# A change to a kernel

A Trainium2 kernel in raw Bass. Each change is traced through the code before it is run; then its result is given, and at the end why.

## The inputs

The reference program's inputs, by name, type and shape:

~~~text
x: float32 [8, 112, 1024]
ctx_4096: float32 [8, 375, 1024]
L0_attn_W_in: float32 [4096, 1024]
L0_attn_conv_w: float32 [2048, 4]
L0_attn_conv_b: float32 [2048]
L0_attn_W_x: float32 [96, 2048]
L0_attn_W_dt: float32 [2048, 64]
L0_attn_b_dt: float32 [2048]
L0_attn_A_log: float32 [2048, 16]
L0_attn_D: float32 [2048]
L0_attn_W_out: float32 [1024, 2048]
L0_ffn_router_weight: float32 [64, 1024]
L0_ffn_router_bias: float32 [64]
L0_ffn_expert_bias: float32 [64, 1024]
~~~

## The kernel

This version passes the check below. Parts that the changes do not touch are left out, as marked.

~~~python
import concourse.bass as bass
from concourse import mybir
from contextlib import ExitStack
F32 = mybir.dt.float32
F32R = mybir.dt.float32r
ALU = mybir.AluOpType
ACT = mybir.ActivationFunctionType
AX = mybir.AxisListType
B, L, H = 8, 112, 1024
DI, NS, R, KC = 2048, 16, 64, 4
SK = 375
E = 64
P = 128
G, GB = 2, 4
GT = GB * L
NI, NK = DI // P, H // P
NQ, QI = 4, 4
QD = QI * P
SSM = R + 2 * NS
SC = SK // 3
LN_EPS, RMS_EPS = 1e-5, 1e-6
LAG = 2
STEPS = NS * GB
LOG_EXP = "natural_log_exp_and_others"
def small_jobs():
    order = []
    for g in range(G):
        order += [("ssm", g), ("ssm_tokens", g), ("ssm_back", g)]
        for dq in range(NQ):
            if dq == 0:
                order += [("dt", g, 0, i) for i in range(QI)]
            else:
                order += [("y", g, dq - 1, i) for i in range(QI)]
            if dq < NQ - 1:
                order += [("dt", g, dq + 1, i) for i in range(QI)]
        order += [("y", g, NQ - 1, i) for i in range(QI)]
    return {what: n for n, what in enumerate(order)}
MISC = small_jobs()
Y_AT, DT_AT = 1, 5
def narrow(it, n):
    dq = it % NQ
# ... lines 42 to 44 left out
def last_in_bank(step):
    def bank_of(s):
        return drive_bank(s // STEPS, s % STEPS // GB, s % GB)
    return next((s for s in range(step - 1, max(step - 5, -1), -1) if bank_of(s) == bank_of(step)), None)
def job_bank(what):
    kind, i = what[0], what[-1]
    if kind == "y" and what[2] == NQ - 1:
        return i % 2
# ... lines 53 to 64 stand in the diff
        for what, parts in (("out", 2), ("xT1", 2), ("scores", 1), ("eT", 1), ("pv", 2), ("xT2", 2), ("logits", 1),
                            ("wT", 1), ("mix", 2)):
            order += [(what, b, k) for b in range(GB * g, GB * (g + 1)) for k in range(parts)]
    return order
TAIL = tail_uses()
# ... lines 70 to 76 stand in the diff
        def bank(name):
            return stack.enter_context(nc.psum_tensor(name, [P, 512], F32))
        def sem(name):
            return stack.enter_context(nc.semaphore(name))
        xs = sb("xs", [P, G, NI, GT])
        xnT = sb("xnT", [P, NK, B * L])
        c_region = sb("c_region", [P, NS * GT])
        arena = sb("arena", [P, 4 * QI * GT])
        u_region = sb("u_region", [P, 2 * QI * GT])
        gate = sb("gate", [P, QI, GT])
        tmp = sb("tmp", [P, GB * QD])
        h = sb("h", [P, 4, QI, L])
        raw = sb("raw", [P, GT])
# ... lines 90 to 99 stand in the diff
        sm = sb("sm", [L, GB, 16])
        cw = sb("cw", [P, NI, KC])
        cb = sb("cb", [P, NI])
        bdt = sb("bdt", [P, NI])
        dsk = sb("dsk", [P, NI])
        a_neg = sb("a_neg", [P, NI, NS])
        rb = sb("rb", [1, E])
        ones = sb("ones", [1, L])
        eps_ln = sb("eps_ln", [P, 1])
        c_bc = c_region[:, :].rearrange("p (n t) -> p n t", n=NS)
        w_first = arena[:, 0:4 * NK * P].rearrange("p (s n) -> p s n", s=4)
# ... lines 111 to 118 stand in the diff
        y_t = tmp[0:L, :].rearrange("p (b d) -> p b d", b=GB)
        lin = tmp[:, 0:QI * GT].rearrange("p (i t) -> p i t", i=QI)
# ... lines 121 to 134 left out
        Y = [bank(f"y{b}") for b in range(GB)]
        BB = bank("b")
        DB = [bank(f"drive{k}") for k in range(2)]
        ACC = bank("acc")
        TB = Y + [ACC, DB[1]]
# ... lines 140 to 147 stand in the diff
        mv_ready = sem("mv_ready")
        lv_ready = sem("lv_ready")
        rstd_ready = sem("rstd_ready")
        xn_ready = sem("xn_ready")
        lnT_full = sem("lnT_full")
        lnT_used = sem("lnT_used")
        wf_in = [sem(f"wf_in{s}") for s in range(4)]
        xf_full = sem("xf_full")
        conv_started = sem("conv_started")
        conv_chain = sem("conv_chain")
        raw_copied = sem("raw_copied")
        x_silu = sem("x_silu")
        w_in_sem = [sem(f"w_in{s}") for s in range(2)]
        w_used = sem("w_used")
        wdt_in = [sem(f"wdt_in{s}") for s in range(2)]
        misc_full = sem("misc_full")
        ssm_chain = sem("ssm_chain")
        ssm_rows = sem("ssm_rows")
        sq_ready = sem("sq_ready")
        ms_ready = sem("ms_ready")
# ... lines 168 to 175 stand in the diff
        soft_exp = sem("soft_exp")
        soft_done = sem("soft_done")
        dt_ready = sem("dt_ready")
# ... lines 179 to 181 left out
        b_full = sem("b_full")
        drive_done = sem("drive_done")
        scan_done = sem("scan_done")
# ... lines 185 to 187 left out
        gate_raw = sem("gate_raw")
        gate_silu = sem("gate_silu")
        y_skip = sem("y_skip")
        y_ready = sem("y_ready")
        o_cols = sem("o_cols")
# ... lines 193 to 217 left out
        def misc_read(m):
            what = list(MISC)[m]
            it = NQ * what[1] + what[2] if len(what) > 2 else 0
# ... lines 221 to 288 stand in the diff
                sp.dma_start(kT[:, b % 2, :, :], ctx_t[b, :, :, :]).then_inc(t_kT[b % 2], 16)
            def load_kv(b):
                if b >= 2:
                    sp.wait_ge(tail_full, TAIL_AT[("pv", b - 2, 1)] + 1)
                sp.dma_start(kv[:, b % 2, :, :], ctx[b, :, :].rearrange("(c p) n -> p c n", p=SC))\
# ... lines 294 to 303 stand in the diff
            sp.dma_start(rw, w_router).then_inc(const_in, 16)
            sp.dma_start(eb[0:E, :], e_bias).then_inc(const_in, 16)
# ... lines 306 to 374 left out
        def _(act):
            def norm_scale(s, count, mv, lv, rs):
                act.wait_ge(mv, count)
                act.activation(stats[:, s, 14:15], stats[:, s, 13:14], ACT.Ln, bias=eps_ln[0:L, :]).then_inc(lv, 1)
                act.wait_ge(lv, count)
                act.activation(stats[:, s, 15:16], stats[:, s, 14:15], ACT.Exp, scale=-0.5).then_inc(rs, 1)
            def conv_start(psum, i, g):
                act.activation(xs[:, g, i, :], psum[:, 0:GT], ACT.Identity,
                               bias=cb[:, i:i + 1], scale=cw[:, i, KC - 1:KC]).then_inc(conv_started, 1)
            def norm_columns(b):
                for half in range(2):
                    act.wait_ge(lnT_full, 2 * b + half + 1)
                    act.copy(xnT[:, 4 * half:4 * half + 4, b * L:(b + 1) * L],
# ... lines 388 to 408 stand in the diff
                act.copy(ssm_t[:, :], DB[0][0:SSM, 0:GT]).then_inc(ssm_rows, 1)
                act.wait_ge(ssm_chain, 7 * g + 1)
                act.activation(tok_sq, tok, ACT.Square).then_inc(sq_ready, 1)
                act.wait_ge(ms_ready, g + 1)
# ... lines 413 to 418 stand in the diff
                g, dq = it // NQ, it % NQ
                what = ("dt", g, dq, i)
# ... lines 421 to 441 stand in the diff
                a = act.activation(decay[:, state % 2, :, i, 1:L],
                                   dt[:, it % 2, i, :].rearrange("p (b t) -> p b t", b=GB)[:, :, 1:L],
# ... lines 444 to 515 stand in the diff
                    n = TAIL_AT[(what, b, half)]
# ... lines 517 to 558 left out
        def _(pe):
# ... lines 560 to 562 left out
            def norm_turn(b):
                pe.wait_ge(xn_ready, b + 1)
                if b:
                    pe.wait_ge(lnT_used, 2 * b)
# ... lines 567 to 589 stand in the diff
                    pe.wait_ge(scan_done, beside + 1)
                elif what[0] == "y" and what[-1] < 2:
                    pe.wait_ge(scan_done, NQ * (what[1] + 1) * STEPS)
# ... lines 593 to 619 stand in the diff
                    last = transpose(bank_[0:SSM, b * L:(b + 1) * L], nrm[:, g, b, :])
                last.then_inc(misc_full, 1)
            def dt_tile(it, i, beside=None):
                bank_ = small(("dt", it // NQ, it % NQ, i), beside)
                pe.wait_ge(wdt_in[it % 2], 16 * (it // 2 + 1))
                pe.matmul(bank_[:, 0:GT], lhsT=wdt[:, it % 2, i * P:(i + 1) * P], rhs=ssm_t[0:R, :],
                          start=True, stop=True).then_inc(misc_full, 1)
            def y_tile(it, i, beside=None):
                bank_ = small(("y", it // NQ, it % NQ, i), beside)
                pe.wait_ge(y_out, GB * (it + 1))
# ... lines 630 to 642 stand in the diff
                if n == 0 and it:
                    pe.wait_ge(y_out, GB * (it - 1) + b + 1)
                for i in range(QI):
# ... lines 646 to 704 stand in the diff
                                         rhs=xs[:, 1, 8 * hf + k, :], start=(hf == 0 and k == 0),
                                         stop=(hf == 1 and k == 7))
                    last.then_inc(w_used, 1)
# ... lines 708 to 790 left out
        def _(dve):
            def link(ins, chain, count):
                count[0] += 1
                ins.then_inc(chain, 1)
                dve.wait_ge(chain, count[0])
            ln_count = [0]
# ... lines 797 to 816 stand in the diff
                raw = psum[:, 0:GT].rearrange("p (b t) -> p b t", b=GB)
                for back in range(1, KC):
                    ins = dve.scalar_tensor_tensor(col[:, :, back:L], raw[:, :, 0:L - back],
# ... lines 820 to 835 stand in the diff
                link(dve.tensor_copy(tok, DB[1][0:L, 0:GB * SSM].rearrange("p (b d) -> p b d", b=GB)), ssm_chain, count)
# ... lines 837 to 844 left out
                for k, (a, z) in enumerate(parts):
                    ins = dve.tensor_tensor(nrm[:, g, :, a:z], tok[:, :, a:z],
                                            ms[:, k, :].unsqueeze(2).to_broadcast([L, GB, z - a]), ALU.mult)
# ... lines 848 to 860 stand in the diff
                g, dq = it // NQ, it % NQ
                tile = QI * dq + i
                col = xs[:, g, tile, :]
                dve.wait_ge(misc_full, MISC[("y", g, dq, i)] + 1)
                dve.scalar_tensor_tensor(col, col, dsk[:, tile:tile + 1], DB[job_bank(("y", g, dq, i))][:, 0:GT], ALU.mult, ALU.add)\
                   .then_inc(y_skip, 1)
# ... lines 867 to 892 left out
            def tap(i, back, g=1):
                if back == 1:
                    dve.wait_ge(conv_started, NI * g + i + 1)
                else:
                    dve.wait_ge(conv_chain, 3 * (NI * g + i) + back - 1)
                col = xs[:, g, i, :].rearrange("p (b t) -> p b t", b=GB)
                before = raw[:, :].rearrange("p (b t) -> p b t", b=GB)
# ... lines 900 to 910 stand in the diff
                    for n in range(NS):
                        drive(it, n, 0)
# ... lines 913 to 920 stand in the diff
                            drive(it, n, 2)
# ... lines 922 to 926 left out
                        else:
                            drive(it, n, 2)
# ... lines 929 to 938 stand in the diff
                    s = b % GB
                    dve.wait_ge(t_x[s], 16 * (g + 1))
                    for half in range(2):
# ... lines 942 to 944 left out
                        dve.tensor_tensor(part, part, TB[n % 6][0:L, :], ALU.add).then_inc(x1_added, 1)
# ... lines 946 to 1010 left out
        "w_in": tiles(a["L0_attn_W_in"], P),
        "w_out": tiles(a["L0_attn_W_out"], P),
        "w_x": tiles(a["L0_attn_W_x"], SSM),
# ... lines 1014 to 1030 left out
~~~

## The check

Each version is built for the chip and then run in the instruction-level simulator with its race detector on. The run must end, and the outputs must be finite and agree with the reference within bounds. A version can fail by a data race, a semaphore race, a deadlock, NaN or inf, wrong values, a read of memory that it has not written, or a refusal by the build. The simulator fills memory that was never written with NaN and refuses most reads of bytes that still belong to an earlier tile. The race detector takes semaphore waits and drains, with what follows from them, as order. Queue order serves between TensorE's matmuls and transposes, except in the row-tile case below; on another engine it does not order a compute instruction's write after an earlier compute instruction's read, whatever the distance. It also counts as data races, when nothing orders them, two engines on one PSUM bank and 32-partition quadrant, reads included; two matmuls from different row tiles of one tiling mode into one bank and quadrant; and two Pool instructions in which different Q7 cores both read or both write the same 16 partitions, the cores being counted from each operand's start partition. A wait on an engine's compute instruction covers its earlier compute instructions. Most reads of SBUF or PSUM bytes last written under another tensor's name are refused, padding included.

## Change 1, to the kernel above

~~~diff
--- before.py
+++ after.py
@@ -53,12 +53,29 @@
     if kind == "dt" and what[2] == 0:
         return (i + 1) % 2
     return {"ssm": 0, "ssm_tokens": 1, "ssm_back": 0}.get(kind, 1)
-def acc_before(it, j):
-    if it == 0 and j == 0:
-        return None
-    return (it - 1, 7) if j == 0 else (it, j - 1)
-def weight_use(it, j):
-    return 2 * (it // NQ + 1) + 8 * it + j
+EARLY = 4
+QUAD_JOBS = 7
+STRIDE = STEPS // QUAD_JOBS
+def group_jobs():
+    jobs = []
+    for g, kind in enumerate(("x", "out")):
+        n = EARLY
+        jobs += [(kind, g, i) for i in range(EARLY)]
+        for dq in range(NQ):
+            before = 2 if kind == "out" and dq % 2 == 0 else 3
+            quad = [(kind, g, n + i) for i in range(QUAD_JOBS - QI)]
+            gates = [("gate", g, QI * dq + i) for i in range(QI)]
+            jobs += quad[:before] + gates + quad[before:]
+            n += QUAD_JOBS - QI
+    return jobs
+JOBS = group_jobs()
+GROUP_JOBS = len(JOBS) // G
+def job_of(it, p):
+    return it // NQ * GROUP_JOBS + EARLY + it % NQ * QUAD_JOBS + p
+def x_done(it):
+    return EARLY + (it + 1) * (QUAD_JOBS - QI)
+def weight_use(m):
+    return 2 * (m // GROUP_JOBS + 1) + m
 def tail_uses():
     order = []
     for g in range(G):
@@ -70,7 +87,7 @@
 TAIL_AT = {what: n for n, what in enumerate(TAIL)}
 def decoder_layer(nc, x, ctx, ctx_t, w_in, w_out, w_x, w_dt, conv_w, conv_b, b_dt, a_log, d_skip,
                   w_router, b_router, e_bias, out):
-    c_rows = nc.dram_tensor("c_rows", (G, NS, GT), F32, kind="Internal").ap()
+    bc_rows = nc.dram_tensor("bc_rows", (G, 2 * NS, GT), F32, kind="Internal").ap()
     with ExitStack() as stack:
         def sb(name, shape, dtype=F32):
             return stack.enter_context(nc.sbuf_tensor(name, shape, dtype))
@@ -90,10 +107,8 @@
         wr = sb("wr", [P, 2, NK * P])
         wdt = sb("wdt", [R, 2, QD])
         ident = sb("ident", [P, P])
-        ident_r = sb("ident_r", [SSM, SSM], F32R)
         ssm_t = sb("ssm_t", [SSM, GT])
-        bc_hi = sb("bc_hi", [SSM, GT], F32R)
-        bc_lo = sb("bc_lo", [SSM, GT], F32R)
+        b_ring = sb("b_ring", [P, 2, GT])
         nrm = sb("nrm", [L, G, GB, SSM])
         ms = sb("ms", [L, 3, GB])
         stats = sb("stats", [L, GB, 16])
@@ -111,8 +126,8 @@
         dt = arena[:, 0:2 * QI * GT].rearrange("p (s i t) -> p s i t", s=2, i=QI)
         decay = arena[:, 2 * QI * GT:].rearrange("p (s b i t) -> p s b i t", s=2, b=GB, i=QI)
         u = u_region[:, :].rearrange("p (s i t) -> p s i t", s=2, i=QI)
-        xt0 = [c_region[0:L, s * H:(s + 1) * H] for s in range(2)]
-        xn0 = [c_region[0:L, (2 + s) * H:(3 + s) * H] for s in range(2)]
+        xt0 = [c_region[0:L, s * H:(s + 1) * H] for s in range(4)]
+        xn0 = [c_region[0:L, (4 + s) * H:(5 + s) * H] for s in range(3)]
         h_flat = h[:, :, :, :].rearrange("p s i t -> p (s i t)")
         tok = h_flat[0:L, 0:GB * SSM].rearrange("p (b d) -> p b d", b=GB)
         tok_sq = h_flat[0:L, GB * SSM:2 * GB * SSM].rearrange("p (b d) -> p b d", b=GB)
@@ -140,8 +155,7 @@
         OB = [BB, DB[0]]
         const_in = sem("const_in")
         ident_ok = sem("ident_ok")
-        ident_r_ok = sem("ident_r_ok")
-        x_in = [sem(f"x_in{s}") for s in range(2)]
+        x_in = [sem(f"x_in{s}") for s in range(4)]
         a_exp = sem("a_exp")
         a_ready = sem("a_ready")
         ln_chain = sem("ln_chain")
@@ -168,8 +182,8 @@
         ms_log = sem("ms_log")
         rs_ready = sem("rs_ready")
         nrm_ready = sem("nrm_ready")
-        bc_ready = sem("bc_ready")
-        c_stored = sem("c_stored")
+        bc_stored = sem("bc_stored")
+        b_in = [sem(f"b_in{s}") for s in range(2)]
         c_in = [sem(f"c_in{k}") for k in range(4)]
         abs_done = sem("abs_done")
         lin_done = sem("lin_done")
@@ -221,68 +235,88 @@
             return {"ssm": lambda: (ssm_rows, 2 * what[1] + 1), "ssm_tokens": lambda: (ssm_chain, 7 * what[1] + 1),
                     "ssm_back": lambda: (ssm_rows, 2 * what[1] + 2), "dt": lambda: (lin_done, QI * it + what[3] + 1),
                     "y": lambda: (y_skip, QI * it + what[3] + 1)}[what[0]]()
-        def acc_read(it, j):
-            if j >= 4:
-                return gate_raw, QI * it + j - 3
-            if it < NQ:
-                return raw_copied, QI * it + j + 1
-            return o_cols, 2 * (it - NQ) + j // 2 + 1
-        def job_source(it, j):
-            dq = it % NQ
-            if j >= 4:
-                return w_in[NI + 4 * dq + j - 4, :, :]
-            return w_in[4 * dq + j, :, :] if it < NQ else w_out[4 * dq + j, :, :]
+        def acc_read(m):
+            kind, g, i = JOBS[m]
+            if kind == "gate":
+                return gate_raw, QI * NQ * g + i + 1
+            if kind == "x":
+                return raw_copied, i + 1
+            return (o_cols, i // 2 + 1) if i % 2 else None
+        def job_source(m):
+            kind, g, i = JOBS[m]
+            return {"x": w_in[i, :, :], "gate": w_in[NI + i, :, :], "out": w_out[i, :, :]}[kind]
         block = stack.enter_context(nc.Block())
         @block.sync
         def _(sp):
             def load_x(b):
-                sp.dma_start(xt0[b % 2], x[b, :, :]).then_inc(x_in[b % 2], 16)
+                sp.dma_start(xt0[b % 4], x[b, :, :]).then_inc(x_in[b % 4], 16)
             def load_first(i):
                 sp.dma_start(w_first[:, i % 4, :], w_in[i, :, :]).then_inc(wf_in[i % 4], 16)
             def load_weights(n, source):
                 if n >= 2:
                     sp.wait_ge(w_used, n - 1)
                 sp.dma_start(wr[:, n % 2, 0:source.shape[1]], source).then_inc(w_in_sem[n % 2], 16)
+            def load_job(m):
+                load_weights(weight_use(m), job_source(m))
             def load_wdt(it):
                 if it >= 2:
                     sp.wait_ge(misc_full, MISC[("dt", (it - 2) // NQ, (it - 2) % NQ, QI - 1)] + 1)
                 dq = it % NQ
                 sp.dma_start(wdt[:, it % 2, :], w_dt[:, dq * QD:(dq + 1) * QD]).then_inc(wdt_in[it % 2], 16)
-            load_x(0)
-            load_x(1)
-            for t, src in ((cw[:, :, :], conv_w), (cb[:, :], conv_b), (bdt[:, :], b_dt), (dsk[:, :], d_skip),
-                           (a_neg[:, :, :], a_log), (rb[:, :], b_router)):
+            def load_b(state):
+                if state >= 2:
+                    sp.wait_ge(b_full, state - 1)
+                sp.dma_start(b_ring[:, state % 2, :],
+                             bc_rows[state // (NQ * NS), state % NS, :].partition_broadcast(P))\
+                  .then_inc(b_in[state % 2], 16)
+            for b in range(GB):
+                load_x(b)
+            for t, src in ((cw[:, :, :], conv_w), (cb[:, :], conv_b), (a_neg[:, :, :], a_log)):
                 sp.dma_start(t, src).then_inc(const_in, 16)
             for i in range(4):
                 load_first(i)
-            for b in range(2, B):
-                sp.wait_ge(xn_ready, b - 1)
+            for t, src in ((bdt[:, :], b_dt), (dsk[:, :], d_skip), (rb[:, :], b_router)):
+                sp.dma_start(t, src).then_inc(const_in, 16)
+            for hf in range(2):
+                load_weights(hf, w_x[hf, :, :])
+            load_wdt(0)
+            for b in range(GB, B):
+                sp.wait_ge(xn_ready, b - GB + 1)
                 load_x(b)
-                if b > GB:
-                    for i in range(4 * (b - GB), 4 * (b - GB + 1)):
-                        sp.wait_ge(xf_full, i - 3)
-                        load_first(i)
+            for i in range(4, NI):
+                sp.wait_ge(xf_full, i - 3)
+                load_first(i)
             for g in range(G):
-                for hf in range(2):
-                    load_weights(weight_use(NQ * g, 0) - 2 + hf, w_x[hf, :, :])
-                load_wdt(NQ * g)
-                load_weights(weight_use(NQ * g, 0), job_source(NQ * g, 0))
+                if g:
+                    for hf in range(2):
+                        load_weights(weight_use(GROUP_JOBS * g) - 2 + hf, w_x[hf, :, :])
+                    load_wdt(NQ * g)
+                for m in range(2):
+                    load_job(GROUP_JOBS * g + m)
                 sp.wait_ge(ssm_rows, 2 * g + 2)
-                sp.dma_start(c_rows[g, :, :], ssm_t[R + NS:SSM, :]).then_inc(c_stored, 16)
-                sp.wait_ge(c_stored, 16 * (g + 1))
+                sp.dma_start(bc_rows[g, :, :], ssm_t[R:SSM, :]).then_inc(bc_stored, 16)
+                sp.wait_ge(bc_stored, 16 * (g + 1))
+                for n in range(2):
+                    load_b(g * NQ * NS + n)
                 if g:
                     sp.wait_ge(hc_done, NQ * STEPS)
                 for k in range(4):
-                    part = c_rows[g, 4 * k:4 * k + 4, :].rearrange("n t -> (n t)")
+                    part = bc_rows[g, NS + 4 * k:NS + 4 * k + 4, :].rearrange("n t -> (n t)")
                     sp.dma_start(c_region[:, 4 * k * GT:4 * (k + 1) * GT],
                                  part.partition_broadcast(P)).then_inc(c_in[k], 16)
+                    load_job(GROUP_JOBS * g + 2 + k)
                 for dq in range(NQ):
                     it = NQ * g + dq
-                    for j in range(8):
-                        if j == 4 and dq < NQ - 1:
-                            load_wdt(it + 1)
-                        if dq or j:
-                            load_weights(weight_use(it, j), job_source(it, j))
+                    if dq < NQ - 1:
+                        load_wdt(it + 1)
+                    for n in range(NS):
+                        if dq < NQ - 1 or n < NS - 2:
+                            load_b(it * NS + n + 2)
+                        for p in range(QUAD_JOBS):
+                            if (STRIDE * p + STRIDE + 1) // GB == n and job_of(it, p) + 2 < GROUP_JOBS * (g + 1):
+                                load_job(job_of(it, p) + 2)
+                    if (STRIDE * QUAD_JOBS + 1) // GB == NS and dq < NQ - 1:
+                        load_job(job_of(it, QUAD_JOBS - 1) + 2)
             def load_kT(b):
                 if b >= 2:
                     sp.wait_ge(tail_full, TAIL_AT[("scores", b - 2, 0)] + 1)
@@ -294,10 +328,10 @@
                   .then_inc(t_kv[b % 2], 16)
             def load_rows(b):
                 sp.dma_start(xt[b % GB], x[b, :, :]).then_inc(t_x[b % GB], 16)
-            sp.wait_ge(w_used, weight_use(2 * NQ - 1, 3) + 1)
+            sp.wait_ge(w_used, weight_use(JOBS.index(("out", 1, NI - 1))) + 1)
             for b in range(GB):
                 load_rows(b)
-            n0 = weight_use(2 * NQ - 1, 7) + 1
+            n0 = weight_use(len(JOBS) - 1) + 1
             for j in range(2):
                 load_weights(n0 + j, w_out[j, :, :])
             sp.wait_ge(hc_done, 2 * NQ * STEPS)
@@ -388,21 +422,28 @@
                              Y[2 + half][:, 0:4 * L].rearrange("p (k t) -> p k t", k=4)).then_inc(lnT_used, 1)
             act.preload_act_table_set(LOG_EXP)
             act.wait_ge(ident_ok, 3)
+            norm_scale(0, 1, mv_ready, lv_ready, rstd_ready)
+            for b in range(GB):
+                if b < GB - 1:
+                    norm_scale(b + 1, b + 2, mv_ready, lv_ready, rstd_ready)
+                norm_columns(b)
             act.wait_ge(const_in, 16 * 6)
             act.activation(a_neg[:, :, :], a_neg[:, :, :], ACT.Exp).then_inc(a_exp, 1)
-            for b in range(GB):
-                norm_scale(b % 2, b + 1, mv_ready, lv_ready, rstd_ready)
-                norm_columns(b)
-            for b in range(GB, B):
-                norm_scale(b % 2, b + 1, mv_ready, lv_ready, rstd_ready)
-                for i in range(4 * (b - GB), 4 * (b - GB + 1)):
-                    act.wait_ge(xf_full, i + 1)
-                    conv_start(Y[i % 2], i, 0)
-                norm_columns(b)
+            for i in range(NI):
+                if i < GB:
+                    norm_scale(i, GB + i + 1, mv_ready, lv_ready, rstd_ready)
+                act.wait_ge(xf_full, i + 1)
+                conv_start(Y[i % 2], i, 0)
+                if i < GB:
+                    norm_columns(GB + i)
+                else:
+                    done = range(GB) if i == GB else range(i - 1, i)
+                    act.wait_ge(conv_chain, 3 * i)
+                    part = xs[:, 0, done[0]:i, :]
+                    act.activation(part, part, ACT.Silu).then_inc(x_silu, len(done))
             act.wait_ge(conv_chain, 3 * NI)
-            for dq in range(NQ):
-                part = xs[:, 0, QI * dq:QI * (dq + 1), :]
-                act.activation(part, part, ACT.Silu).then_inc(x_silu, 1)
+            part = xs[:, 0, NI - 1, :]
+            act.activation(part, part, ACT.Silu).then_inc(x_silu, 1)
             act.preload_act_table_set(LOG_EXP)
             def ssm_norm(g):
                 act.wait_ge(misc_full, MISC[("ssm", g)] + 1)
@@ -413,6 +454,7 @@
                 act.activation(ms[:, :, :], ms[:, :, :], ACT.Ln).then_inc(ms_log, 1)
                 act.wait_ge(ms_log, g + 1)
                 act.activation(ms[:, :, :], ms[:, :, :], ACT.Exp, scale=-0.5).then_inc(rs_ready, 1)
+                early(g, 0)
                 act.wait_ge(misc_full, MISC[("ssm_back", g)] + 1)
                 act.copy(ssm_t[:, :], DB[0][0:SSM, 0:GT]).then_inc(ssm_rows, 1)
             def soft_start(it, i):
@@ -421,21 +463,22 @@
                 act.wait_ge(misc_full, MISC[what] + 1)
                 act.activation(lin[:, i, :], DB[job_bank(what)][:, 0:GT], ACT.Identity,
                                bias=bdt[:, QI * dq + i:QI * dq + i + 1]).then_inc(lin_done, 1)
-            def soft_abs(it):
+            def soft_abs(it, i=slice(None), count=QI):
                 act.wait_ge(lin_done, QI * (it + 1))
                 if it >= 2:
                     act.wait_ge(u_ready, QI * (it - 1))
-                act.activation(dt[:, it % 2, :, :], lin, ACT.Abs).then_inc(abs_done, 1)
-            def soft_log(it):
-                d = dt[:, it % 2, :, :]
-                act.wait_ge(abs_done, it + 1)
-                act.activation(d, d, ACT.Exp, scale=-1.0).then_inc(soft_exp, 1)
-                act.wait_ge(soft_exp, it + 1)
-                act.activation(d, d, ACT.Ln, bias=1.0).then_inc(soft_done, 1)
+                act.activation(dt[:, it % 2, i, :], lin[:, i, :], ACT.Abs).then_inc(abs_done, count)
+            def soft_log(it, i=slice(None), first=0, count=QI):
+                d = dt[:, it % 2, i, :]
+                after = QI * it + first + count
+                act.wait_ge(abs_done, after)
+                act.activation(d, d, ACT.Exp, scale=-1.0).then_inc(soft_exp, count)
+                act.wait_ge(soft_exp, after)
+                act.activation(d, d, ACT.Ln, bias=1.0).then_inc(soft_done, count)
             def decay_tile(it, n, i):
                 state = it * NS + n
+                act.wait_ge(dt_ready, QI * it + i + 1)
                 if i == 0:
-                    act.wait_ge(dt_ready, QI * (it + 1))
                     if state >= 2:
                         act.wait_ge(scan_done, GB * (state - 1))
                 tile = QI * (it % NQ) + i
@@ -444,72 +487,100 @@
                                    ACT.Exp, scale=a_neg[:, tile, n:n + 1])
                 if i == QI - 1:
                     a.then_inc(decay_ready, 1)
+            def b_copy(state):
+                act.wait_ge(b_in[state % 2], 16 * (state // 2 + 1))
+                if state:
+                    act.wait_ge(drive_done, GB * state)
+                act.copy(BB[:, 0:GT], b_ring[:, state % 2, :]).then_inc(b_full, 1)
+            def x_silus(first, last):
+                act.wait_ge(conv_chain, 3 * (NI + last))
+                part = xs[:, 1, first:last, :]
+                act.activation(part, part, ACT.Silu).then_inc(x_silu, last - first)
             def silus(it):
                 act.wait_ge(gate_raw, QI * (it + 1))
                 act.activation(gate[:, :, :], gate[:, :, :], ACT.Silu).then_inc(gate_silu, 1)
-                if it < NQ:
-                    act.wait_ge(conv_chain, 3 * (NI + QI * (it + 1)))
-                    part = xs[:, 1, QI * it:QI * (it + 1), :]
-                    act.activation(part, part, ACT.Silu).then_inc(x_silu, 1)
+                if it < NQ - 1:
+                    x_silus(x_done(it - 1) if it else 0, x_done(it))
                 act.preload_act_table_set(LOG_EXP)
             def y_rows(it):
                 act.wait_ge(dt_ready, QI * (it + 1))
                 for b in range(GB):
                     act.wait_ge(yT_done, (it + 1) * STEPS - GB + b + 1)
                     act.copy(y_t[:, b, :], Y[b][0:L, :]).then_inc(y_out, 1)
-            def projected(it, j):
-                if it >= NQ and j in (0, 2):
+            def projected(m):
+                kind, g, i = JOBS[m]
+                if kind == "out" and i % 2 == 0:
                     return
-                act.wait_ge(w_used, weight_use(it, j) + 1)
-                if j >= 4:
+                act.wait_ge(w_used, weight_use(m) + 1)
+                if kind == "gate":
+                    it = NQ * g + i // QI
                     if it:
                         act.wait_ge(y_ready, QI * it)
-                    act.copy(gate[:, j - 4, :], ACC[:, 0:GT]).then_inc(gate_raw, 1)
-                elif it < NQ:
-                    i = QI * it + j
+                    act.copy(gate[:, i % QI, :], ACC[:, 0:GT]).then_inc(gate_raw, 1)
+                elif kind == "x":
                     act.wait_ge(conv_chain, 3 * (NI + i))
                     act.copy(raw[:, :], ACC[:, 0:GT]).then_inc(raw_copied, 1)
                     act.wait_ge(raw_copied, i + 1)
                     conv_start(raw, i, 1)
                 else:
-                    act.copy(xnT[:, 2 * (it - NQ) + j // 2, 0:GT], ACC[:, 0:GT]).then_inc(o_cols, 1)
+                    act.copy(xnT[:, i // 2, 0:GT], ACC[:, 0:GT]).then_inc(o_cols, 1)
+            def early(g, j):
+                projected(GROUP_JOBS * g + j)
             for g in range(G):
                 ssm_norm(g)
+                first = NQ * g
                 for i in range(QI):
-                    soft_start(NQ * g, i)
-                soft_abs(NQ * g)
-                soft_log(NQ * g)
+                    soft_start(first, i)
+                early(g, 1)
+                for i in range(QI):
+                    soft_abs(first, i, 1)
+                for i in range(QI):
+                    soft_log(first, i, i, 1)
+                b_copy(first * NS)
                 if g == 0:
                     act.wait_ge(zero_cols, 1)
                     act.wait_ge(a_ready, 1)
                 for i in range(QI):
-                    decay_tile(NQ * g, 0, i)
+                    decay_tile(first, 0, i)
+                early(g, 2)
                 for dq in range(NQ):
                     it = NQ * g + dq
                     for n in range(NS):
-                        for b in range(GB):
+                        for i in range(QI):
                             if n < NS - 1:
-                                decay_tile(it, n + 1, b)
+                                decay_tile(it, n + 1, i)
                             elif dq < NQ - 1:
-                                decay_tile(it + 1, 0, b)
-                            if b == 0 and n % 2 == 0 and n:
-                                projected(it, n // 2 - 1)
-                            if b == 1 and n == 0 and dq:
-                                y_rows(it - 1)
-                            if b == 2 and dq < NQ - 1:
-                                if DT_AT <= n < DT_AT + QI:
-                                    soft_start(it + 1, n - DT_AT)
-                                if n == DT_AT + QI - 1:
-                                    soft_abs(it + 1)
-                                if n == DT_AT + QI:
-                                    soft_log(it + 1)
+                                decay_tile(it + 1, 0, i)
+                        if n == 0 and dq == 0:
+                            early(g, 3)
                         if n == 0 and dq > 0:
+                            projected(job_of(it - 1, QUAD_JOBS - 1))
+                        ends = [divmod(STRIDE * p + STRIDE + 1, GB) for p in range(QUAD_JOBS)]
+                        for p in range(QUAD_JOBS):
+                            if ends[p][0] == n and ends[p][1] < 3:
+                                projected(job_of(it, p))
+                        if n < NS - 1 or dq < NQ - 1:
+                            b_copy(it * NS + n + 1)
+                        for p in range(QUAD_JOBS):
+                            if ends[p] == (n, 3):
+                                projected(job_of(it, p))
+                        if dq < NQ - 1 and DT_AT <= n < DT_AT + QI:
+                            soft_start(it + 1, n - DT_AT)
+                        if dq < NQ - 1 and n == DT_AT + QI - 1:
+                            soft_abs(it + 1)
+                        if dq < NQ - 1 and n == DT_AT + QI:
+                            soft_log(it + 1)
+                        if n == 0 and dq > 0:
+                            y_rows(it - 1)
                             silus(it - 1)
-                    projected(it, 7)
+                        if it == NQ - 1 and n == 11:
+                            x_silus(x_done(it - 1), NI)
+                            act.preload_act_table_set(LOG_EXP)
+                projected(job_of(NQ * (g + 1) - 1, QUAD_JOBS - 1))
                 y_rows(NQ * (g + 1) - 1)
                 silus(NQ * (g + 1) - 1)
             def out_columns(ho):
-                act.wait_ge(w_used, weight_use(2 * NQ - 1, 7) + 1 + 2 * (ho + 1))
+                act.wait_ge(w_used, weight_use(len(JOBS) - 1) + 1 + 2 * (ho + 1))
                 act.copy(xnT[:, ho, GT:2 * GT], OB[ho % 2][:, 0:GT]).then_inc(o_cols, 1)
             def columns(what, b, ready):
                 for half in range(2):
@@ -567,23 +638,11 @@
                 for half in range(2):
                     for k in range(4):
                         last = transpose(Y[2 + half][:, k * L:(k + 1) * L],
-                                         xn0[b % 2][:, (4 * half + k) * P:(4 * half + k + 1) * P])
+                                         xn0[b % 3][:, (4 * half + k) * P:(4 * half + k + 1) * P])
                     last.then_inc(lnT_full, 1)
             pe.wait_ge(ident_ok, 3)
             for b in range(GB):
                 norm_turn(b)
-            pe.wait_ge(lnT_used, 2 * GB)
-            for b in range(GB, B):
-                for i in range(4 * (b - GB), 4 * (b - GB + 1)):
-                    pe.wait_ge(wf_in[i % 4], 16 * (i // 4 + 1))
-                    if i >= 2:
-                        pe.wait_ge(conv_chain, 3 * (i - 1))
-                    for k in range(NK):
-                        last = pe.matmul(Y[i % 2][:, 0:GT], lhsT=w_first[:, i % 4, k * P:(k + 1) * P],
-                                         rhs=xnT[:, k, 0:GT], start=(k == 0), stop=(k == NK - 1))
-                    last.then_inc(xf_full, 1)
-                norm_turn(b)
-            pe.wait_ge(lnT_used, 2 * B)
             def small(what, beside=None):
                 m = MISC[what]
                 if beside is not None:
@@ -593,27 +652,27 @@
                 elif m >= 2:
                     pe.wait_ge(*misc_read(m - 2))
                 return DB[job_bank(what)]
-            def ssm_steps(g):
-                bank_ = small(("ssm", g))
-                first = weight_use(NQ * g, 0) - 2
-                for i in range(NI):
-                    n = first + i // 8
-                    if i % 8 == 0:
-                        pe.wait_ge(w_in_sem[n % 2], 16 * (n // 2 + 1))
-                    if i % QI == 0:
-                        pe.wait_ge(x_silu, NQ * g + i // QI + 1)
-                    last = pe.matmul(bank_[0:SSM, 0:GT], lhsT=wr[:, n % 2, (i % 8) * SSM:(i % 8 + 1) * SSM],
-                                     rhs=xs[:, g, i, :], start=(i == 0), stop=(i == NI - 1))
-                    if i == 7:
-                        last.then_inc(w_used, 1)
-                last.then_inc(misc_full, 1)
-                pe.wait_ge(misc_full, MISC[("ssm", g)] + 1)
-                pe.sem_inc(w_used, 1)
+            def ssm_product(g, i):
+                bank_ = small(("ssm", g)) if i == 0 else DB[job_bank(("ssm", g))]
+                n = weight_use(GROUP_JOBS * g) - 2 + i // 8
+                if i % 8 == 0:
+                    pe.wait_ge(w_in_sem[n % 2], 16 * (n // 2 + 1))
+                pe.wait_ge(x_silu, NI * g + i + 1)
+                last = pe.matmul(bank_[0:SSM, 0:GT], lhsT=wr[:, n % 2, (i % 8) * SSM:(i % 8 + 1) * SSM],
+                                 rhs=xs[:, g, i, :], start=(i == 0), stop=(i == NI - 1))
+                if i == 7:
+                    last.then_inc(w_used, 1)
+                if i == NI - 1:
+                    last.then_inc(misc_full, 1)
+                    pe.wait_ge(misc_full, MISC[("ssm", g)] + 1)
+                    pe.sem_inc(w_used, 1)
+            def ssm_tokens(g):
                 bank_ = small(("ssm_tokens", g))
                 pe.wait_ge(ssm_rows, 2 * g + 1)
                 for b in range(GB):
                     last = transpose(bank_[0:L, b * SSM:(b + 1) * SSM], ssm_t[:, b * L:(b + 1) * L])
                 last.then_inc(misc_full, 1)
+            def ssm_back(g):
                 bank_ = small(("ssm_back", g))
                 pe.wait_ge(nrm_ready, g + 1)
                 for b in range(GB):
@@ -630,13 +689,6 @@
                 for b in range(GB):
                     last = transpose(bank_[:, b * L:(b + 1) * L], y_t[:, b, i * P:(i + 1) * P])
                 last.then_inc(misc_full, 1)
-            def b_all(it, n):
-                step = it * STEPS + n * GB
-                if step:
-                    pe.wait_ge(drive_done, step)
-                one_row = ident_r[:, R + n:R + n + 1].to_broadcast([SSM, P])
-                pe.matmul(BB[:, 0:GT], lhsT=one_row, rhs=bc_hi[:, :], start=True, stop=False)
-                pe.matmul(BB[:, 0:GT], lhsT=one_row, rhs=bc_lo[:, :], start=False, stop=True).then_inc(b_full, 1)
             def sum_states(step):
                 it, n, b = step // STEPS, step % STEPS // GB, step % GB
                 pe.wait_ge(hc_done, step + 1)
@@ -646,59 +698,88 @@
                     last = transpose(Y[b][0:L, i * P:(i + 1) * P], h[:, b, i, :],
                                      last=(n == NS - 1 and i == QI - 1), start=(n == 0 and i == 0))
                 last.then_inc(yT_done, 1)
-            def projection(it, j, k):
-                g = it // NQ
-                n = weight_use(it, j)
-                opens = not (g and j in (1, 3))
+            def projection(m, k):
+                kind, g, i = JOBS[m]
+                n = weight_use(m)
+                opens = kind != "out" or i % 2 == 0
                 if k == 0:
                     pe.wait_ge(w_in_sem[n % 2], 16 * (n // 2 + 1))
-                    if opens and acc_before(it, j):
-                        pe.wait_ge(*acc_read(*acc_before(it, j)))
-                if j >= 4 or g == 0:
-                    rhs = xnT[:, k, GT:2 * GT] if g or j < 4 else xnT[:, k, 0:GT]
+                    if opens and m:
+                        pe.wait_ge(*acc_read(m - 1))
+                if kind == "out":
+                    rhs = xs[:, 0, 8 * (i % 2) + k, :]
                 else:
-                    rhs = xs[:, 0, 8 * (j % 2) + k, :]
-                closes = k == NK - 1 and not (g and j in (0, 2))
+                    half = 1 if kind == "x" else g
+                    rhs = xnT[:, k, half * GT:(half + 1) * GT]
                 last = pe.matmul(ACC[:, 0:GT], lhsT=wr[:, n % 2, k * P:(k + 1) * P], rhs=rhs,
-                                 start=(k == 0 and opens), stop=closes)
+                                 start=(k == 0 and opens), stop=(k == NK - 1 and (kind != "out" or i % 2 == 1)))
                 if k == NK - 1:
                     last.then_inc(w_used, 1)
+            def early(g, j, ks):
+                for k in ks:
+                    projection(GROUP_JOBS * g + j, k)
+            for i in range(NI):
+                pe.wait_ge(wf_in[i % 4], 16 * (i // 4 + 1))
+                if i == 0:
+                    pe.wait_ge(lnT_used, 2 * GB)
+                if i >= 2:
+                    pe.wait_ge(conv_chain, 3 * (i - 1))
+                for k in range(NK):
+                    last = pe.matmul(Y[i % 2][:, 0:GT], lhsT=w_first[:, i % 4, k * P:(k + 1) * P],
+                                     rhs=xnT[:, k, 0:GT], start=(k == 0), stop=(k == NK - 1))
+                last.then_inc(xf_full, 1)
+                if i < GB:
+                    norm_turn(GB + i)
+                if i >= GB + 1:
+                    for t in (range(3) if i == GB + 1 else range(i - 3, i - 2) if i < NI - 1 else range(i - 3, i - 1)):
+                        ssm_product(0, t)
+            pe.wait_ge(lnT_used, 2 * B)
             for g in range(G):
-                ssm_steps(g)
+                if g == 0:
+                    early(g, 0, range(0, 3))
+                    ssm_product(g, NI - 2)
+                    ssm_product(g, NI - 1)
+                    early(g, 0, range(3, 5))
+                else:
+                    for i in range(NI):
+                        ssm_product(g, i)
+                    for i in range(QI):
+                        y_tile(NQ * g - 1, i)
+                    pe.wait_ge(y_ready, NQ * QI)
+                ssm_tokens(g)
+                early(g, 0, range(5 if g == 0 else 0, 8))
+                ssm_back(g)
+                early(g, 1, range(2))
                 pe.wait_ge(ssm_rows, 2 * g + 2)
                 for i in range(QI):
                     dt_tile(NQ * g, i)
-                pe.wait_ge(bc_ready, 2 * (g + 1))
-                b_all(NQ * g, 0)
-                if g == 1:
-                    pe.wait_ge(y_ready, NQ * QI)
+                    early(g, 1, range(2 + i, 3 + i))
+                early(g, 1, range(2 + QI, 8))
+                early(g, 2, range(8))
+                early(g, 3, range(8))
                 for dq in range(NQ):
                     it = NQ * g + dq
                     for n in range(NS):
                         for b in range(GB):
                             step = it * STEPS + n * GB + b
-                            if b == 3 and (n < NS - 1 or dq < NQ - 1):
-                                b_all(it + (n + 1) // NS, (n + 1) % NS)
                             if b == 2 and dq > 0 and Y_AT <= n < Y_AT + QI:
                                 y_tile(it - 1, n - Y_AT, step - 1)
                             if b == 2 and dq < NQ - 1 and DT_AT <= n < DT_AT + QI:
                                 dt_tile(it + 1, n - DT_AT, step - 1)
                             if step - LAG >= NQ * g * STEPS:
                                 sum_states(step - LAG)
-                            j, q = n // 2, n % 2 * GB + b
-                            if q:
-                                projection(it, j, q - 1)
-                            if q == 7:
-                                projection(it, j, 7)
+                            p, k = divmod(step % STEPS, STRIDE)
+                            if p < QUAD_JOBS and k:
+                                projection(job_of(it, p), k - 1)
                 for step in range(NQ * (g + 1) * STEPS - LAG, NQ * (g + 1) * STEPS):
                     sum_states(step)
-                for i in range(QI):
-                    y_tile(NQ * (g + 1) - 1, i)
+            for i in range(QI):
+                y_tile(NQ * G - 1, i)
             def output_tile(ho):
                 if ho >= 2:
                     pe.wait_ge(o_cols, NK + ho - 1)
                 for hf in range(2):
-                    n = weight_use(2 * NQ - 1, 7) + 1 + 2 * ho + hf
+                    n = weight_use(len(JOBS) - 1) + 1 + 2 * ho + hf
                     pe.wait_ge(w_in_sem[n % 2], 16 * (n // 2 + 1))
                     for k in range(8):
                         last = pe.matmul(OB[ho % 2][:, 0:GT], lhsT=wr[:, n % 2, k * P:(k + 1) * P],
@@ -797,20 +878,26 @@
             conv_count = [0]
             tail_count = [0]
             def norm_stats(rows, s, ready, chain, count):
-                link(dve.bn_stats(stats[:, s, 0:6], rows[:, 0:512]), chain, count)
-                link(dve.bn_stats(stats[:, s, 6:12], rows[:, 512:1024]), chain, count)
+                for half in range(2):
+                    dve.bn_stats(stats[:, s, 6 * half:6 * half + 6],
+                                 rows[:, half * 512:(half + 1) * 512]).then_inc(chain, 1)
+                count[0] += 2
+                dve.wait_ge(chain, count[0])
                 dve.bn_aggr(stats[:, s, 12:14], stats[:, s, 0:12]).then_inc(ready, 1)
             def norm_apply(normed, rows, s, count, rs, ready):
                 dve.wait_ge(rs, count)
                 dve.tensor_scalar(normed, rows, stats[:, s, 12:13], stats[:, s, 15:16],
                                   ALU.subtract, ALU.mult).then_inc(ready, 1)
-            def norm_row(b):
-                s = b % 2
-                dve.wait_ge(x_in[s], 16 * (b // 2 + 1))
+            def row_stats(b):
+                s = b % 4
+                dve.wait_ge(x_in[s], 16 * (b // 4 + 1))
+                if b >= 4:
+                    dve.wait_ge(xn_ready, b - 3)
                 norm_stats(xt0[s], s, mv_ready, ln_chain, ln_count)
-                if b >= 2:
-                    dve.wait_ge(lnT_full, 2 * (b - 1))
-                norm_apply(xn0[s], xt0[s], s, b + 1, rstd_ready, xn_ready)
+            def row_apply(b):
+                if b >= 3:
+                    dve.wait_ge(lnT_full, 2 * (b - 2))
+                norm_apply(xn0[b % 3], xt0[b % 4], b % 4, b + 1, rstd_ready, xn_ready)
             def conv(psum, i, g):
                 dve.wait_ge(conv_started, NI * g + i + 1)
                 col = xs[:, g, i, :].rearrange("p (b t) -> p b t", b=GB)
@@ -820,16 +907,18 @@
                                                    cw[:, i, KC - 1 - back:KC - back], col[:, :, back:L],
                                                    ALU.mult, ALU.add)
                     link(ins, conv_chain, conv_count)
-            dve.wait_ge(ident_ok, 3)
-            dve.tensor_copy(ident_r[:, :], ident[0:SSM, 0:SSM]).then_inc(ident_r_ok, 1)
+            row_stats(0)
             for b in range(GB):
-                norm_row(b)
+                if b < GB - 1:
+                    row_stats(b + 1)
+                row_apply(b)
+            for i in range(NI):
+                if i < GB:
+                    row_stats(GB + i)
+                    row_apply(GB + i)
+                conv(Y[i % 2], i, 0)
             dve.wait_ge(a_exp, 1)
             dve.tensor_scalar(a_neg[:, :, :], a_neg[:, :, :], -1.0, None, ALU.mult).then_inc(a_ready, 1)
-            for b in range(GB, B):
-                norm_row(b)
-                for i in range(4 * (b - GB), 4 * (b - GB + 1)):
-                    conv(Y[i % 2], i, 0)
             def ssm_norm(g):
                 count = [7 * g]
                 dve.wait_ge(misc_full, MISC[("ssm_tokens", g)] + 1)
@@ -848,13 +937,8 @@
                     if k < 2:
                         link(ins, ssm_chain, count)
                 ins.then_inc(nrm_ready, 1)
-                dve.wait_ge(ssm_rows, 2 * g + 2)
-                dve.tensor_copy(bc_hi[:, :], ssm_t[:, :]).then_inc(bc_ready, 1)
-                dve.wait_ge(bc_ready, 2 * g + 1)
-                dve.tensor_tensor(bc_lo[:, :], ssm_t[:, :], bc_hi[:, :].bitcast(F32), ALU.subtract)\
-                   .then_inc(bc_ready, 1)
             def soft_add(it, i):
-                dve.wait_ge(soft_done, it + 1)
+                dve.wait_ge(soft_done, QI * it + i + 1)
                 d = dt[:, it % 2, i, :]
                 dve.scalar_tensor_tensor(d, lin[:, i, :], 0.0, d, ALU.max, ALU.add).then_inc(dt_ready, 1)
             def y_tile(it, i):
@@ -900,11 +984,28 @@
                 dve.scalar_tensor_tensor(col[:, :, back:L], before[:, :, 0:L - back],
                                          cw[:, i, KC - 1 - back:KC - back], col[:, :, back:L],
                                          ALU.mult, ALU.add).then_inc(conv_chain, 1)
+            def taps(it, pair):
+                if it == 0 and 2 <= pair < 2 + KC - 1:
+                    tap(EARLY - 1, pair - 1)
+                for p in range(QUAD_JOBS - QI):
+                    back = pair - (STRIDE * p + STRIDE + 1) // 2
+                    if it < NQ and 1 <= back < KC:
+                        tap(x_done(it - 1) + p, back)
             dve.wait_ge(zero_cols, 1)
             for g in range(G):
+                if g:
+                    for i in range(QI):
+                        y_tile(NQ * g - 1, i)
                 ssm_norm(g)
+                if g == 0:
+                    for i in range(2):
+                        for back in range(1, KC):
+                            tap(i, back)
                 for i in range(QI):
                     soft_add(NQ * g, i)
+                if g == 0:
+                    for back in range(1, KC):
+                        tap(2, back)
                 for dq in range(NQ):
                     it = NQ * g + dq
                     dve.wait_ge(u_ready, QI * (it + 1))
@@ -913,8 +1014,7 @@
                         drive(it, n, 1)
                         scan(it, n, 0)
                         scan(it, n, 1)
-                        if g == 0 and 2 <= n < 10:
-                            tap(QI * it + n // 2 - 1, 3 if n % 2 else 1)
+                        taps(it, 2 * n)
                         if dq < NQ - 1 and 10 <= n < 10 + QI:
                             soft_add(it + 1, n - 10)
                         if narrow(it, n):
@@ -929,10 +1029,9 @@
                             drive(it, n, 3)
                             scan(it, n, 2)
                             scan(it, n, 3)
-                        if g == 0 and 2 <= n < 10 and n % 2 == 0:
-                            tap(QI * it + n // 2 - 1, 2)
-                for i in range(QI):
-                    y_tile(NQ * (g + 1) - 1, i)
+                        taps(it, 2 * n + 1)
+            for i in range(QI):
+                y_tile(NQ * G - 1, i)
             for g in range(G):
                 batches = range(GB * g, GB * (g + 1))
                 for b in batches:
~~~

### Trace

1. The diff in order:
   - Job list: `group_jobs`, `job_of`, `x_done`, `weight_use` replace the eight jobs per quad.
   - DRAM `bc_rows` replaces `c_rows`; `b_ring` replaces `ident_r`, `bc_hi`, `bc_lo`.
   - `xt0` gets 4 slots and `xn0` gets 3 in `c_region`; `x_in` gets 4 semaphores.
   - `bc_stored` and `b_in` replace `c_stored` and `bc_ready`.
   - `acc_read` and `job_source` are indexed by job. SP gets `load_b` and a new load order.
   - ACT: new start, finer `x_silu`, per-tile softplus, `b_copy` into BB, moved `projected`.
   - PE: `ssm_steps` is split, `b_all` is gone, early projections are added, and group 0's last y tiles move behind group 1's ssm products.
   - DVE: split statistics, `taps`, moved y tiles.

2. Job list. Each group has 4 + 4*7 = 32 jobs, with 16 of each kind. For "out", dq 0 gives 4,5, gates, 6; dq 1 gives 7,8,9, gates; dq 2 gives 10,11, gates, 12; dq 3 gives 13,14,15, gates. Does a gate split an accumulating pair in ACC? Pairs (6,7) and (12,13) are adjacent across the quads, so none is split. `weight_use(0)` = 2, `weight_use(31)` = 33, `weight_use(32)` = 36, and the w_x halves of group 1 take 34 and 35. The numbering has no gap.

3. Space. The removed tensors take 384 + 1792 + 1792 bytes per partition and `b_ring` takes 3584, so the use shrinks. Seven slots of 1024 fill `c_region`'s 16*448 = 7168 floats exactly.

4. Norm start. For b=4, `load_x` waits xn_ready 1, and `row_stats` waits x_in[0] at 32 and xn_ready 1. `row_apply(4)` waits lnT_full 4, which is turn 1, the last reader of xn0[1]. For b=7 the counts are 4, 4 and 10. Both `bn_stats` write disjoint columns and one wait covers them. The slots are ordered.

5. Group 0 ssm. At i=5 products 0..2 need x_silu 3; ACT gives 4 at i=4 after conv_chain 12. At i=15 products 12 and 13 need 14, given at ACT's i=14. `early(0, 0, range(0, 3))` needs use 2 in wr slot 0, loaded once w_used is 1, which product 7 gives. The last product waits misc_full 1, and MISC[("ssm", 0)] = 0. This part runs.

6. Could raw and conv_chain block ACT in group 0? Ends are (2,2), (4,3), (7,0), and taps for p=0,1,2 start at pairs 6, 10, 15. `projected(job_of(0, 0))` waits conv_chain 60, met by `tap(3, 3)` in pair 4, the first half of n=2. Job p=1 waits 63, met at pair 8. Job p=2 waits 66, met at pair 12. In quad 3 the last tap is pair 17, so `x_silus(13, 16)` at n=11 finds conv_chain 96. The x_silu total is 16 + 7 + 3 + 3 + 3 = 32.

7. BB. `b_copy(state)` waits drive_done 4*state before ACT overwrites the bank, and `load_b(state)` waits b_full state-1 before it refills the slot. State 2 waits 1, state 64 waits 63. At n=0 of a later quad, `b_copy` waits for four drives; their scans need the former quad's last transposes, which PE issues by its step 64*it + 1, before it needs y_out for the new quad. No cycle arises there.

8. The group boundary on PE. Group 1 now runs
   `for i in range(NI): ssm_product(g, i)` and only then
   `for i in range(QI): y_tile(NQ * g - 1, i)`.
   Does the numbering in MISC follow this order? `small_jobs` is printed, and the diff leaves it alone. Group 0 contributes 3 + 16 dt + 16 y = 35 entries, and its last four, numbers 31 to 34, are ("y", 0, 3, 0..3). ("ssm", 1) is number 35.

9. `ssm_product(1, 0)` calls `small(("ssm", 1))` with `beside` None. The kind is not "y", so the branch is `elif m >= 2: pe.wait_ge(*misc_read(m - 2))`. Entry 33 is ("y", 0, 3, 2), with it = 3, so the wait is y_skip >= 4*3 + 2 + 1 = 15.

10. Who raises y_skip to 15? Only DVE's `y_tile`, one per tile. Quads 0 to 2 give 12. Tiles 12 to 15 come from `y_tile(NQ * g - 1, i)` at g=1, and the first waits `misc_full, MISC[("y", 0, 3, 0)] + 1` = 32. misc_full stands at 3 + 16 + 12 = 31. The 32nd increment would be PE's own product or y tile, both behind the wait on y_skip 15. PE is in program order for these waits, so PE and DVE wait on each other.

11. Could another wait or increment break the cycle? The printed misc_full increments all belong to PE's small jobs. Even past `small`, the last product would bring misc_full to 32 while PE waits `MISC[("ssm", 1)] + 1` = 36, with the four y tiles still behind it. The second block is independent of the first. Moving the calls in DVE does not help, since its tiles wait for the same PE work.

12. Remaining places. The final y tiles of group 1 come after all its jobs, in MISC order. The early "out" jobs read `xs[:, 0, ...]` after PE's wait on y_ready 16, so their data would be ready. `xnT` columns 0:GT are overwritten only in group 1, after the group 0 gates read them.

13. Weighing. The startup, the ring for B and the job schedule close. The boundary block depends on no timing: PE waits for y_skip 15 with 12 reachable. The forecast is a hang as group 1 starts, on every schedule, with no earlier fault found in the printed lines.

Verdict before the run: it deadlocks (chance of passing: 4 in 100).

### Result

The version deadlocked.

~~~text
DeadlockException: Deadlock detected!
simulate(): machine quiescent with 20 timeline(s) still parked — deadlock:
  core 0 I-10576: parked on SemWait { wait: SyncWait { sync_type: semaphore, id: 129, ant_name: Some("misc_full"), wait_mode: sem_ge_imm, wait_value: Some(32), wait_reg: None }, receive_overhead_ns: 7 }
  core 0 I-1215: parked on SemWait { wait: SyncWait { sync_type: semaphore, id: 160, ant_name: Some("y_skip"), wait_mode: sem_ge_imm, wait_value: Some(13), wait_reg: None }, receive_overhead_ns: 8 }
  core 0 I-3002: parked on SemWait { wait: SyncWait { sync_type: semaphore, id: 129, ant_name: Some("misc_full"), wait_mode: sem_ge_imm, wait_value: Some(36), wait_reg: None }, receive_overhead_ns: 8 }
[cut]
~~~

## Trying a fix

Steps 8 to 11 found this fault. Misc_full 32 is DVE's wait, 36 likely ACT's in `ssm_norm(1)`; y_skip 13 likely belongs to a left-out consumer. PE's y_skip 15 would lie in the cut part. PE must issue jobs in MISC order, which also keeps DB[0] safe.

~~~diff
--- before.py
+++ after.py
@@ -742,8 +742,8 @@
                     early(g, 0, range(3, 5))
                 else:
+                    for i in range(QI):
+                        y_tile(NQ * g - 1, i)
                     for i in range(NI):
                         ssm_product(g, i)
-                    for i in range(QI):
-                        y_tile(NQ * g - 1, i)
                     pe.wait_ge(y_ready, NQ * QI)
                 ssm_tokens(g)
~~~

The four y tiles bring misc_full to 32 through 35, so DVE can bring y_skip to 16 and `ssm_product(1, 0)` passes its wait for 15; its last product then makes 36. The products still precede the wait on y_ready. Only the order of PE's boundary work returns to the old one; the job schedule, ring and early projections stay. The risk is a later race or stall in group 1 or the tail that the hang hid. Chance of passing: 77 in 100.

The patched version passed the check.

The pass confirms that issuing the y tiles first removes the hang and that no second fault stood behind it in the simulator; the patched version was not run on a chip. The patch cures the fault and gives up one part of the change, the group 1 ssm products ahead of the last y tiles. Keeping that part would mean mending `small_jobs`, with new waits for DB[0]. The message names no engine: the wait for 36 read as ACT's is a printed line of `ssm_norm`, while the consumer that waits for y_skip 13 stands in left-out lines.

## Why change 1 failed

The deciding rule is the code's own: a count wait placed ahead, on one engine, of the work that its increments need cannot be met. Before the change PE issued these jobs in the order of `small_jobs`, which protected the lines. A chip would hang too; the Trainium skill's page "Debugging Trainium Hangs" lists unsatisfiable semaphore waits as a cause.

The trace in hindsight. The forecast was right. Steps 8 to 10 decided it, and step 11 also holds. The result does not print PE's own wait on 15 in its uncut part. The patched version keeps the startup, the B ring and the projection schedule, so the doubts closed in steps 2 to 7 caused no failure there.

To carry over. When jobs that share one counting semaphore are issued in a new order, recompute each job's number in the table and check that no wait derived from it needs, directly or through another engine, work that the waiting engine issues only after that wait. Then recheck the bank each moved job takes.
